# A change to a kernel

A Trainium2 kernel in Tile. Each change is traced through the code before it is run; then its result is given, and at the end why.

## The inputs

The reference program's inputs, by name, type and shape:

~~~text
x: float32 [2708, 256]
adj: int32 [2708, 2708]
L0_gnn_W: float32 [256, 256]
L0_gnn_a: float32 [512]
L0_ffn_Wg: float32 [256, 8]
L0_ffn_bg: float32 [8]
L0_ffn_W1: float32 [8, 256, 1024]
L0_ffn_b1: float32 [8, 1024]
L0_ffn_W2: float32 [8, 1024, 256]
L0_ffn_b2: float32 [8, 256]
L1_gnn_W_gcn: float32 [255, 255]
L1_gnn_W_att: float32 [256, 256]
L1_gnn_a_att: float32 [512, 1]
L1_ffn_gate_w: float32 [256, 16]
L1_ffn_gate_b: float32 [16]
L1_ffn_w1: float32 [16, 256, 512]
L1_ffn_b1: float32 [16, 512]
L1_ffn_w2: float32 [16, 512, 256]
L1_ffn_b2: float32 [16, 256]
L1_ffn_gamma: float32 [256]
L1_ffn_beta: float32 [256]
~~~

## The kernel

This version passes the check below. Parts that the changes do not touch are left out, as marked.

~~~python
import math
from contextlib import ExitStack
import concourse.bass as bass
import concourse.tile as tile
from concourse import mybir
from concourse.masks import make_identity
from concourse._compat import with_exitstack
F32 = mybir.dt.float32
F32R = mybir.dt.float32r
F8 = mybir.dt.float8e4
BF16 = mybir.dt.bfloat16
ET = mybir.EngineType
LANDED = mybir.DependencyInfo(mybir.DependencyClass.Sync, mybir.DependencyReason.DATA)
I32 = mybir.dt.int32
AF = mybir.ActivationFunctionType
OP = mybir.AluOpType
AX = mybir.AxisListType
PSUM = bass.MemoryType.PSUM
DRAM = bass.MemoryType.DRAM
P = 128
LN_EPS = 1e-5
TINY = 2.0 ** -100
MIN_NORM = 1e-15
THETA_EPS = 2.0 ** -23
LEAST = math.acosh(1.0 + THETA_EPS)
LN_TABLE = "natural_log_exp_and_others"
TANH_TABLE = "exp_and_others"
class Turns:
    def __init__(self):
        self.now, self.due = 0, []
    def start(self, piece, after=0):
        self.due.append([self.now + after, piece])
    def step(self):
        for entry in list(self.due):
            if entry[0] <= self.now:
                wait = next(entry[1], None)
                if wait is None:
                    self.due.remove(entry)
                else:
                    entry[0] = self.now + wait
        self.now += 1
    def finish(self):
        while self.due:
            self.now = max(self.now, min(entry[0] for entry in self.due))
            self.step()
# ... lines 46 to 71 left out
):
    nc = tc.nc
    ctx.enter_context(tc.manual_schedule(engines={ET.PE, ET.Activation, ET.DVE, ET.SP}))
    N, D = x.shape
    DC = D // P
    T = -(-N // P)
    TF = N // P
    TAIL = N - TF * P
    assert D == 256 and 0 < TAIL < P and T == TF + 1
    tiles = [(t, P if t < TF else TAIL) for t in range(T)]
# ... lines 82 to 84 left out
    sixes = [tiles[k:k + 6] for k in range(0, T, 6)]
    W = T * P
    RW = D + 3
    const = ctx.enter_context(tc.tile_pool(name="const", bufs=1))
    row = ctx.enter_context(tc.tile_pool(name="row", bufs=2))
    sm = ctx.enter_context(tc.tile_pool(name="scalars", bufs=1))
    dram = ctx.enter_context(tc.tile_pool(name="dram", bufs=1, space=DRAM))
    stage = {}
    def psum_stage(**tags):
        if "scope" in stage:
            stage["scope"].close()
        stage["scope"] = ExitStack()
        stage["n"] = stage.get("n", 0) + 1
        stage["pool"] = stage["scope"].enter_context(
            tc.tile_pool(name=f"psum{stage['n']}", bufs=1, space=PSUM))
        stage["tags"] = tags
    ctx.callback(lambda: stage["scope"].close())
    def ps_tile(name, tag="wide", dtype=F32):
        return stage["pool"].tile([P, 2048 // mybir.dt.size(dtype)], dtype, name=name, tag=tag,
                                  bufs=stage["tags"][tag])
    def row_tile(name, bufs):
        return row.tile([P, D], F32, name=name, tag=name, bufs=bufs)
    psum_stage(wide=2, mt=2, acc=4)
    def broadcast_rows(name, src, offset, n, queue=nc.gpsimd, pool=const):
        tl = pool.tile([P, n], F32, name=name)
        queue.dma_start(
            tl, bass.AP(tensor=src.tensor, offset=src.offset + offset, ap=[[0, P], [1, n]])
        )
        return tl
    def rows_in_chunks(name, src, pool=const, queue=nc.gpsimd):
        tl = pool.tile([P, DC, src.shape[1]], F32, name=name)
        queue.dma_start(tl, src.rearrange("(c p) f -> p c f", p=P))
        return tl
    mask_scope = ctx.enter_context(ExitStack())
    mask_t = mask_scope.enter_context(tc.tile_pool(name="mask", bufs=1)).tile(
        [P, T, W], F8, name="mask_t")
    room_scope = ExitStack()
    rooms = [room_scope.enter_context(tc.tile_pool(name=f"room{k}", bufs=1)).tile(
        [P, 4096], F32, name=f"room{k}") for k in range(2)]
    a0_scope = ExitStack()
    a0_pool = a0_scope.enter_context(tc.tile_pool(name="a0", bufs=1))
    def adj_rows(i):
        return rooms[i % 2][:, :N].bitcast(I32)
    def mask_rows(i):
        return rooms[i % 2][:, N:N + N // 2].bitcast(BF16)
    def load_adj(i, r):
        nc.sync.dma_start(adj_rows(i)[:r], adj[i * P:i * P + r, :])
    x_all = a0_pool.tile([P, T, D], F32, name="x_all")
    LAG = 4
    def load_x(t0, t1):
        nc.sync.dma_start(
            x_all[:, t0:t1, :], x[t0 * P:t1 * P, :].rearrange("(t p) d -> p t d", p=P)
        )
    def z_tile(name):
        return a0_pool.tile([P, 2 * P], F32, name=name, tag="z", bufs=LAG + 3)
# ... lines 140 to 153 left out
    ident = const.tile([P, P], F32, name="ident")
    make_identity(nc, ident)
    def filled(name, value, cols=1, dtype=F32, pool=const):
        tl = pool.tile([P, cols], dtype, name=name)
        nc.gpsimd.memset(tl, value)
        return tl
    def counted(name, pattern, base, step, cols, dtype=F32):
        tl = const.tile([P, cols], dtype, name=name)
        nc.gpsimd.iota(tl, pattern=pattern, base=base, channel_multiplier=step,
                       allow_small_or_imprecise_dtypes=True)
        return tl
    eps, x_total = filled("eps", LN_EPS), filled("x_total", 0.0, D, pool=a0_pool)
    nc.scalar.preload_act_table_set(LN_TABLE)
    w0_t = a0_pool.tile([P, DC, D + 3], F32, name="w0_t")
    for c in range(DC):
        ps = ps_tile("w0_ps")
# ... lines 170 to 174 left out
    def score_weights():
        raw = a0_pool.tile([P, DC, 2], F32, name="raw")
        for c in range(DC):
            for k in range(2):
                junk = row_tile("junk", 4)
                nc.vector.scalar_tensor_tensor(
                    junk, w0_t[:, c, :D], 1.0, a0[k], op0=OP.mult, op1=OP.mult,
                    accum_out=raw[:, c, k:k + 1])
        for k, (which, coef) in enumerate(((1, 0.2), (1, 0.8), (0, 0.8))):
            nc.scalar.activation(w0_t[:, :, D + k], raw[:, :, which], AF.Copy, scale=coef)
    count = [0]
    def stat(n, dtype=F32):
        count[0] += 1
        small = n <= 24
        return sm.tile([P, 24 if small else 48], dtype, name=f"stat{count[0]}",
                       tag="stat" if small else "stat_w", bufs=44 if small else 8)[:, :n]
    def kept(name, fill=None, cols=T):
        tl = sm.tile([P, cols], F32, name=name)
        if fill is not None:
            nc.gpsimd.memset(tl, fill)
        return tl
    def ts(a, s1, op0, s2=None, op1=None, dtype=F32):
        o = stat(a.shape[1], dtype)
        if op1 is None:
            nc.vector.tensor_scalar(o, a, s1, None, op0=op0)
        else:
            nc.vector.tensor_scalar(o, a, s1, s2, op0=op0, op1=op1)
        return o
    def tt(a, b, op, o=None):
        o = stat(a.shape[1]) if o is None else o
        nc.vector.tensor_tensor(o, a, b, op)
        return o
    def sts(a, s, op0, b, op1, o=None):
        o = stat(a.shape[1]) if o is None else o
        nc.vector.scalar_tensor_tensor(o, a, s, b, op0=op0, op1=op1)
        return o
    def recip(a):
        o = stat(a.shape[1])
        nc.vector.reciprocal(o, a)
        return o
    def newton(v, y, plus=0.0, o=None):
        h = sts(sts(v, plus, OP.add, y, OP.mult), -0.5, OP.mult, y, OP.mult)
        return sts(h, 1.5, OP.add, y, OP.mult, o)
    def rsqrt(v, o=None):
        shifted = ts(v.bitcast(I32), 1, OP.logical_shift_right, dtype=I32)
        y = ts(shifted, -1.0, OP.mult, float(0x5F3759DF), OP.add, dtype=I32).bitcast(F32)
        for _ in range(2):
            y = newton(v, y)
        return newton(v, y, o=o)
# ... lines 224 to 237 left out
    class Norm:
        def __init__(self, name):
            self.mv = kept(f"mv_{name}", 1.0, cols=2 * T).rearrange("p (t k) -> p t k", k=2)
            self.rstd = kept(f"rstd_{name}")
        def stats(self, src, t, r):
            st = row.tile([P, 6], F32, name="bn")
            nc.vector.bn_stats(st[:r], src)
            nc.vector.bn_aggr(self.mv[:r, t, :], st[:r])
        def root(self, group):
            lo, n = group[0][0], len(group)
            o = self.rstd[:, lo:lo + n]
            nc.scalar.activation(o, self.mv[:, lo:lo + n, 1], AF.Ln, bias=eps)
            nc.scalar.activation(o, o, AF.Exp, scale=-0.5)
        def mend(self, group):
            lo, n = group[0][0], len(group)
            o = self.rstd[:, lo:lo + n]
            newton(self.mv[:, lo:lo + n, 1], o, LN_EPS, o)
        def apply(self, dst, src, t, r):
            nc.vector.tensor_scalar(dst, src, self.mv[:r, t, 0:1], self.rstd[:r, t:t + 1],
                                    op0=OP.subtract, op1=OP.mult)
        def shift(self, group):
            lo, n = group[0][0], len(group)
            return sts(self.mv[:, lo:lo + n, 0], -1.0, OP.mult, self.rstd[:, lo:lo + n], OP.mult)
        def apply_s(self, dst, src, t, r, shift):
            nc.scalar.activation(dst, src, AF.Identity, scale=self.rstd[:r, t:t + 1], bias=shift[:r])
    ln_a0 = Norm("a0")
    def turn_rows(src, r, ps=None):
        if ps is None:
            ps = ps_tile("tr_ps")[:, :D].rearrange("p (c n) -> p c n", n=P)
        for c in range(DC):
            nc.tensor.transpose(ps[:, c, :r], src[:, c * P:(c + 1) * P], ident[:r, :r])
        return ps[:, :, :r]
    def project(ps, lhsT, w, r):
        for c in range(DC):
            nc.tensor.matmul(ps, lhsT[:, c, :r], w[:, c, :], start=(c == 0), stop=(c == DC - 1))
# ... lines 273 to 275 left out
    ident_bf = const.tile([P, P], BF16, name="ident_bf")
# ... lines 277 to 284 left out
    w1x = const.tile([P, DC, 2 * D], F32, name="w1x")
# ... lines 286 to 294 left out
    of_32 = const.tile([P, 1], F32, name="of_32")
# ... lines 296 to 298 left out
    def blocks_of(E):
        return (2 * N - E) // P + E
    def sums_d(name, zero=False):
        t = dram.tile([N + P, D], F32, name=name)
        if zero:
            nc.sync.dma_start(t[:TF * P, :].rearrange("(t p) d -> p t d", p=P),
                              nobody[:, :D].unsqueeze(1).to_broadcast([P, TF, D]))
            nc.sync.dma_start(t[TF * P:N, :], nobody[:TAIL, :D])
        nc.sync.dma_start(t[N:, :], nobody[:, :D])
        return t
    class Router:
        def __init__(self, layer, E, groups, w_gate, b_gate):
            self.w_gate, self.b_gate, self.E, self.layer = w_gate, b_gate, E, layer
            self.blocks = NB = blocks_of(E)
            self.rows_d = dram.tile([NB * P, RW], F32, name=f"rows_d{layer}")
            self.logits = sm.tile([P, T, E], F32, name=f"logits{layer}")
            nc.gpsimd.memset(self.logits, 0.0)
            self.hot = sm.tile([P, T, 2, E], BF16, name=f"hot{layer}")
            self.place = sm.tile([P, T, 2], I32, name=f"place{layer}")
            self.tail = sm.tile([P, T, 3], F32, name=f"tail{layer}")
# ... lines 319 to 322 left out
            self.ends = sm.tile([P, len(groups), E], F32, name=f"ends{layer}")
            nc.gpsimd.memset(self.ends, 2.0 ** 22)
            self.groups, self.xt, self.ps, self.rows, self.moves = groups, {}, {}, {}, []
        def fill(self, lo=0, hi=None):
            hi = self.blocks if hi is None else min(hi, self.blocks)
            nc.sync.dma_start(self.rows_d[lo * P:hi * P, :].rearrange("(b p) d -> p b d", p=P),
                              nobody.unsqueeze(1).to_broadcast([P, hi - lo, RW]))
        def turn(self, two):
            ps = ps_tile("tr_ps").rearrange("p (t c n) -> p t c n", c=DC, n=P)
            for q, (t, r) in enumerate(two):
                turn_rows(self.rows[t][:r, :D], r, ps[:, q])
            self.xt[two[0][0]] = ps
        def evict(self, two):
            ps = self.xt.pop(two[0][0])
            xt = row.tile([P, 2, DC, P], F32, name="xts", bufs=2)
            if two[1][1] == P:
                nc.scalar.copy(xt, ps)
            else:
                for q, (t, r) in enumerate(two):
                    nc.scalar.copy(xt[:, q, :, :r], ps[:, q, :, :r])
            for q, (t, r) in enumerate(two):
                self.xt[t] = xt[:, q]
        def gate(self, two):
            ps = ps_tile("gate_ps")[:, :2 * self.E].rearrange("p (t e) -> p t e", e=self.E)
            for q, (t, r) in enumerate(two):
                project(ps[:r, q], self.xt.pop(t), self.w_gate, r)
            self.ps[two[0][0]] = ps
        def take(self, two):
            ps = self.ps.pop(two[0][0])
            for q, (t, r) in enumerate(two):
                nc.vector.tensor_tensor(self.logits[:r, t, :], ps[:r, q], self.b_gate[:r], OP.add)
        def scratch(self, n):
            return row_tile("junk", 4)[:, :n * self.E]
        def pick(self, group, k):
            E, lo, n = self.E, group[0][0], len(group)
            hi = lo + n
            def tiled(v):
                return v.rearrange("p (t e) -> p t e", e=E)
            order = rank[E].unsqueeze(1).to_broadcast([P, n, E])
            seen = self.logits[:, lo:hi]
            if k == 0:
                self.top, first = stat(n), self.tail[:, lo:hi, 1]
                top = self.top
            else:
                rest = tiled(self.scratch(n))
                nc.vector.scalar_tensor_tensor(rest, self.hot[:, lo:hi, 0], -3e38, seen,
                                               op0=OP.mult, op1=OP.add)
                seen, top, first = rest, stat(n), stat(n)
            nc.vector.tensor_reduce(top, seen, AX.X, OP.max)
            at = tiled(self.scratch(n))
            nc.vector.tensor_tensor(at, seen, top.unsqueeze(2).to_broadcast([P, n, E]), OP.is_equal)
            nc.vector.tensor_tensor(at, at, order, OP.mult)
            nc.vector.tensor_reduce(first, at, AX.X, OP.max)
            if group[-1][1] < P:
                nc.vector.tensor_tensor(first, first, valid[:, lo:hi], OP.mult)
            nc.vector.tensor_tensor(self.hot[:, lo:hi, k], order,
                                    first.unsqueeze(2).to_broadcast([P, n, E]), OP.is_equal)
            if k == 1:
                nc.vector.tensor_tensor(self.tail[:, lo:hi, 2], self.top, top, OP.subtract)
                for t, r in group:
                    nc.gpsimd.tensor_copy(self.rows[t][:r, D:], self.tail[:r, t])
        def rank(self, group):
            E, lo, n = self.E, group[0][0], len(group)
            hot = self.hot[:, lo:lo + n]
            bank = ps_tile("rank_ps")
            ps = bank[:, :2 * n * E].rearrange("p (t k e) -> p t k e", k=2, e=E)
            sums = bank[:, 256:256 + E]
            nc.tensor.matmul(ps, tri, hot, start=True, stop=False)
            nc.tensor.matmul(ps[:, :, 1], ones_bf, hot[:, :, 0], start=False, stop=n == 1)
            for q in range(n - 1):
                m = 2 * (n - 1 - q)
                for k in range(2):
                    nc.tensor.matmul(ps[:, q + 1:].rearrange("p t k e -> p (t k) e"), ones_bf,
                                     hot[:, q, k].unsqueeze(1).to_broadcast([P, m, E]),
                                     start=False, stop=q == n - 2 and k == 1)
            for q in range(n):
                for k in range(2):
                    nc.tensor.matmul(sums, ones_bf, hot[:, q, k], start=q + k == 0,
                                     stop=q == n - 1 and k == 1)
            self.ps[lo] = ps, sums
        def number(self, group):
            E, lo, n, g = self.E, group[0][0], len(group), self.groups.index(group)
            ps, sums = self.ps.pop(lo)
            hot = self.hot[:, lo:lo + n].rearrange("p t k e -> p (t k) e")
            ps = ps.rearrange("p t k e -> p (t k) e")
            v = nc.vector
            def small(name, dtype=F32):
                return row.tile([P, E], dtype, name=name, tag=f"{name}{E}", bufs=2)
            def wide(a):
                return a.unsqueeze(1).to_broadcast([P, 2 * n, E])
            over, pages, ends = small("over"), small("pages", I32), self.ends[:, g]
            v.tensor_tensor(over, sums, self.room, OP.subtract)
            v.tensor_scalar(pages, over, 0.0, P - 1.0, op0=OP.max, op1=OP.add)
            v.tensor_scalar(pages, pages, 7, 7, op0=OP.logical_shift_right,
                            op1=OP.logical_shift_left)
            v.tensor_tensor_scan(ends, pages, pages, self.ends[:, g - 1, E - 1:] if g else 0.0,
                                 op0=OP.add, op1=OP.bypass)
            jump = small("jump")
            v.tensor_tensor(jump, ends, pages, OP.subtract)
            v.tensor_tensor(jump, jump, self.page, OP.subtract)
            at = self.scratch(2 * n).rearrange("p (t e) -> p t e", e=E)
            past = self.scratch(2 * n).rearrange("p (t e) -> p t e", e=E)
            v.tensor_tensor(past, ps, wide(self.room), OP.is_ge)
            v.tensor_tensor(at, ps, wide(self.next), OP.add)
            v.tensor_tensor(past, past, wide(jump), OP.mult)
            v.tensor_tensor(at, at, past, OP.add)
            v.tensor_tensor(at, at, hot, OP.mult)
            with nc.allow_low_precision(reason="whole numbers below 2 ** 24"):
                v.tensor_reduce(self.place[:, lo:lo + n].rearrange("p t k -> p (t k)"), at, AX.X,
                                OP.add)
            v.copy_predicated(self.page, pages, ends)
            v.tensor_tensor(self.room, pages, over, OP.subtract)
            v.tensor_tensor(self.next, self.page, self.room, OP.subtract)
            for t, r in group:
                for k in range(2):
                    ins = nc.gpsimd.indirect_dma_start(
                        out=self.rows_d[:, :], in_=self.rows[t][:r], in_offset=None,
                        out_offset=bass.IndirectOffsetOnAxis(ap=self.place[:r, t, k:k + 1],
                                                             axis=0))
                    for other in self.moves:
                        tc.declare_no_dep(ins.ins, other, reason="every row has its place")
                    self.moves.append(ins.ins)
                del self.rows[t]
        def whose(self, name):
            NB, E, G = self.blocks, self.E, len(self.groups)
            whole, each = stat(1), stat(1)
            junk = row.tile([P, G * E], F32, name="ended", tag=f"ended{E}", bufs=1)
# ... lines 450 to 460 left out
    def parts_of(name, b2):
        E = b2.shape[0]
        whole = [a0_pool.tile([P, D], F32, name="xn", bufs=4) for _ in range(2)]
        part = [a0_pool.tile([P, D], F32, name="xt", bufs=3)[:, :P].bitcast(BF16) for _ in range(3)]
# ... lines 465 to 472 left out
        res = const.tile([P, D], BF16, name=name)
# ... lines 474 to 477 left out
    class Experts:
        def __init__(self, layer, router, w1, b1, w2, func, sums, rooms):
            self.layer, self.router, self.w1, self.w2 = layer, router, w1, w2
            self.func, self.sums, self.b1 = func, sums, b1
            _, _, self.F = w1.shape
            self.FC, self.NB = self.F // P, router.blocks
            self.rooms, self.rows = [], {}
            for room in rooms:
                self.add_room(room)
        def add_room(self, room):
            n = DC * self.F
            self.rooms.append((room[:, :n].rearrange("p (c f) -> p c f", f=self.F),
                               room[:, n:].rearrange("p (c d) -> p c d", d=D)))
        def table(self, ps, name, pool):
            tl = pool.tile([1, self.NB], I32, name=f"{name}{self.layer}")
            nc.scalar.copy(tl, ps[:1])
            return tl
        def choose(self, b, table):
            self.e = nc.values_load(table[0:1, b:b + 1], engines=[ET.SP], min_val=0,
                                    max_val=self.router.E - 1)
        def load_w1(self, b):
            nc.sync.dma_start(self.rooms[b % len(self.rooms)][0], self.w1[bass.ds(self.e, 1)].rearrange(
                "o (c p) f -> p (o c) f", p=P))
        def load_w2(self, b):
            nc.sync.dma_start(self.rooms[b % len(self.rooms)][1], self.w2[bass.ds(self.e, 1)].rearrange(
                "o (c p) d -> p (o c) d", p=P))
        def load_first(self, pool):
            table = self.table(self.router.whose("early_ps"), "early", pool)
            for b in range(2):
                self.choose(b, table)
                self.load_w1(b)
                self.load_w2(b)
        def fetch(self, b):
            xg = self.pool.tile([P, RW], F32, name="xg", bufs=8)
            ins = nc.sync.dma_start(xg, self.router.rows_d[b * P:(b + 1) * P, :])
            for other in self.router.moves:
                tc.add_manual_dep(ins.ins, other.name, LANDED, reason="any group's row")
            self.rows[b] = xg
        def tables(self):
            NB, plan = self.NB, self.pool
            ps = self.router.whose("whose_ps")
            self.whose = self.table(ps, "whose", plan)
            hot = plan.tile([P, NB], F32, name=f"hot_e{self.layer}")
            nc.vector.tensor_scalar(hot, ps, of_32, None, op0=OP.is_equal)
            self.hot = plan.tile([P, NB], BF16, name=f"hot_b{self.layer}")
            nc.gpsimd.tensor_copy(self.hot, hot)
            self.mine = plan.tile([P, NB], F32, name=f"mine{self.layer}")
            nc.vector.tensor_scalar(self.mine, ps, -1.0, float(self.router.E), op0=OP.mult,
                                    op1=OP.add)
            self.bias = plan.tile([P, self.FC, NB], F32, name=f"bias{self.layer}")
            for f in range(self.FC):
                ps = ps_tile("bias_ps")
                nc.tensor.matmul(ps[:, :NB], self.b1_rows[:, f * P:(f + 1) * P], hot[:self.router.E],
                                 start=True, stop=True)
                nc.scalar.copy(self.bias[:, f, :], ps[:, :NB])
        def turn(self, b):
            xt = self.pool.tile([P, DC, P], F32, name="xg_t", bufs=2)
            nc.scalar.copy(xt, turn_rows(self.rows[b][:, :D], P))
            return xt
        def weigh(self, b):
            xg = self.rows[b]
            side, w = (self.pool.tile([P, 1], F32, name=nm, bufs=3) for nm in ("side", "w"))
            nc.vector.tensor_scalar(side, xg[:, D + 1:D + 2], self.mine[:, b:b + 1], -0.5,
                                    op0=OP.is_equal, op1=OP.add)
            nc.scalar.activation(w, xg[:, D + 2:D + 3], AF.Tanh, scale=side)
            return w
        def hidden(self, b, xt):
            ht = self.pool.tile([P, self.FC, P], F32, name="ht", bufs=2)
            w1_b = self.rooms[b % len(self.rooms)][0]
            for f in range(self.FC):
                ps = ps_tile("hid_ps")
                for c in range(DC):
                    nc.tensor.matmul(ps[:, :P], w1_b[:, c, f * P:(f + 1) * P], xt[:, c, :],
                                     start=(c == 0), stop=(c == DC - 1))
                nc.scalar.activation(ht[:, f, :], ps[:, :P], self.func,
                                     bias=self.bias[:, f, b:b + 1])
            return ht
        def outputs(self, b, ht, w):
            ps = ps_tile("out_ps", "acc")
            nc.tensor.matmul(ps[:, :D], self.hot[:96, b:b + 1].to_broadcast([96, P]),
                             b2_parts[self.layer][:96],
                             start=True, stop=False)
            for f in range(self.FC):
                nc.tensor.matmul(ps[:, :D], ht[:, f, :], self.rooms[b % len(self.rooms)][1][:, f, :],
                                 start=False, stop=(f == self.FC - 1))
            nc.vector.tensor_scalar(w, w, 0.5, 0.5, op0=OP.mult, op1=OP.add)
            yo = self.pool.tile([P, D], F32, name="yo", bufs=4)
            nc.vector.tensor_scalar(yo, ps[:, :D], w, None, op0=OP.mult)
            nc.gpsimd.indirect_dma_start(
                out=self.sums[b % len(self.sums)][:, :], in_=yo, in_offset=None,
                out_offset=bass.IndirectOffsetOnAxis(ap=self.rows.pop(b)[:, D:D + 1].bitcast(I32),
                                                     axis=0), compute_op=OP.add)
        def run(self, pool, aside=lambda: None, beside=lambda b: None):
            self.pool = pool
            self.add_room(pool.tile([P, 2 * DC * self.F], F32, name="room2"))
            self.b1_rows = pool.tile(list(self.b1.shape), F32, name=f"b1_{self.layer}")
            nc.sync.dma_start(self.b1_rows, self.b1)
            for b in range(5):
                self.fetch(b)
            self.tables()
            aside()
            xts, late = {0: self.turn(0)}, None
            for b in range(self.NB):
                if b + 2 < self.NB:
                    self.choose(b + 2, self.whose)
                    self.load_w1(b + 2)
                ht = self.hidden(b, xts.pop(b))
                if b + 1 < self.NB:
                    xts[b + 1] = self.turn(b + 1)
                if late is not None:
                    self.outputs(*late)
                if b + 2 < self.NB:
                    self.load_w2(b + 2)
                if b + 5 < self.NB:
                    self.fetch(b + 5)
                late = (b, ht, self.weigh(b))
                beside(b)
            self.outputs(*late)
    router0 = Router(0, E0, pairs, wg0, bg0)
    ln_f0 = Norm("f0")
    g_all = a0_pool.tile([P, T, D + 3], F32, name="g_all0")
    e_bc = a0_pool.tile([P, W], F32, name="e_bc")
    nc.gpsimd.memset(g_all[:, TF, D:], 0.0)
    nc.gpsimd.memset(g_all[:, TF, D:D + 1], TINY)
    KT = TAIL + 1
    xts, accs, zs, mts = {}, {}, {}, {}
    def front(t, r):
        xn = a0_pool.tile([P, D], F32, name="xn", bufs=4)
# ... lines 606 to 608 left out
        ps = turn_rows(xn[:r], r)
        yield 1
        xt = a0_pool.tile([P, D], F32, name="xt", bufs=3).rearrange("p (c n) -> p c n", n=P)
        nc.scalar.copy(xt[:, :, :r], ps)
        yield 1
        ps = ps_tile("h_ps", "acc")
        project(ps[:r, :D + 3], xt, w0_t, r)
        yield 1 if t < TF else 2
        nc.scalar.activation(g_all[:r, t, D:], ps[:r, D:D + 3], AF.Exp)
        nc.scalar.activation(g_all[:r, t, :D], ps[:r, :D], AF.Copy, scale=g_all[:r, t, D:D + 1])
# ... lines 619 to 621 left out
    def front_mean():
        ps = ps_tile("total_ps", "acc")[:, :DC * 32].rearrange("p (c n) -> p c n", n=32)
        for c in range(DC):
            nc.tensor.matmul(ps[:, c], x_total[:, c * P:(c + 1) * P], ones_f, start=True, stop=True)
        total = a0_pool.tile([P, DC, 32], F32, name="total")
        yield 1
        nc.scalar.copy(total, ps)
        yield 1
        mean = ps_tile("mean_ps", "acc")
        project(mean[:32, :D], total, w0_t[:, :, :D], 32)
        yield 1
        nc.scalar.activation(g_all[:32, TF, :D], mean[:32, :D], AF.Copy, scale=TINY / N)
    def front_spread(pair):
        ps = ps_tile("e_ps", "acc")
        for k, (t, r) in enumerate(pair):
            nc.tensor.transpose(ps[:, k * P:k * P + r],
                                g_all[:r, t, D + 2:D + 3].to_broadcast([r, P]), ident[:r, :r])
        yield 1
        lo = pair[0][0] * P
        n = (len(pair) - 1) * P + pair[-1][1]
        nc.vector.tensor_copy(e_bc[:, lo:lo + n], ps[:, :n])
    def mask_turn(i, r, part):
        ps = ps_tile("mt_ps", "mt", BF16).rearrange("p (c n) -> p c n", n=P)
        for k, (c, w) in enumerate(tiles[8 * part:8 * part + 8]):
            nc.tensor.transpose(ps[:w, k, :r], mask_rows(i)[:r, c * P:c * P + w], ident_bf[:r, :r])
        mts[i, part] = ps
    def mask_keep(i, r, part):
        ps, cs = mts.pop((i, part)), tiles[8 * part:8 * part + 8]
        full = sum(w == P for _, w in cs)
        lo = cs[0][0]
        nc.scalar.copy(mask_t[:, lo:lo + full, i * P:i * P + r], ps[:, :full, :r],
                       saturate=False)
        if full < len(cs):
            nc.scalar.copy(mask_t[:TAIL, TF, i * P:i * P + r], ps[:TAIL, full, :r], saturate=False)
    def mask_tile(i, r, first, turn, keep):
        nc.vector.tensor_scalar(mask_rows(i)[:r], adj_rows(i)[:r], 0.0, None, op0=OP.is_gt)
        if i + 2 < T:
            load_adj(*tiles[i + 2])
        yield first
        for part in range(3):
            mask_turn(i, r, part)
            yield keep
            mask_keep(i, r, part)
            yield turn - keep
    def weigh(pair, j):
        k = P if j < TF else KT
        lo, n = pair[0][0] * P, (len(pair) - 1) * P + pair[-1][1]
        zr = a0_pool.tile([P, 2 * P], F32, name="zr", bufs=3)
        nc.scalar.activation(zr[:k, :n], e_bc[:k, lo:lo + n], AF.Relu, bias=minus_one[:k],
                             scale=g_all[:k, j, D + 1:D + 2])
        z = z_tile("z")
        nc.vector.scalar_tensor_tensor(z[:k, :n], zr[:k, :n], 1.0, mask_t[:k, j, lo:lo + n],
                                       op0=OP.add, op1=OP.mult)
        zs[pair[0][0], j] = z
    def gather(pair, j):
        k = P if j < TF else KT
        z = zs.pop((pair[0][0], j))
        for q, (i, r) in enumerate(pair):
            if j == 0:
                accs[i] = ps_tile("att_ps", "acc")
            nc.tensor.matmul(accs[i][:r, :D + 1], z[:k, q * P:q * P + r], g_all[:k, j, :D + 1],
                             start=(j == 0), stop=(j == TF))
    def close0(pair, ahead, behind):
        for i, r in pair:
            ps = accs.pop(i)
            ri = row.tile([P, 1], F32, name="rinv")
# ... lines 688 to 697 left out
        for t, r in pair:
            router0.rows[t] = a0_pool.tile([P, RW], F32, name="xr", bufs=6)
# ... lines 700 to 718 left out
    experts0 = Experts(0, router0, L0_ffn_W1, L0_ffn_b1, L0_ffn_W2, AF.Gelu, sums0, rooms)
    def mask_first(k):
        yield from mask_tile(*tiles[k], 1, 2, 1)
# ... lines 722 to 726 left out
    def read_tile():
        group = next(g for g in firsts if g[0][0] <= read <= g[-1][0])
        ln_a0.stats(x_all[:group[read - group[0][0]][1], read, :], *group[read - group[0][0]])
        if read == group[-1][0]:
            turns.start(deviations(group))
    def deviations(group):
        ln_a0.root(group)
        yield 1
        ln_a0.mend(group)
    START = T - 1
    for step in range(START + T * len(pairs)):
        for _ in range(fills.get(step, 0)):
# ... lines 739 to 746 left out
        if step < T:
            turns.start(front(*tiles[step]))
        if step == T:
            turns.start(front_mean())
        if step == START:
            sums0 += [sums_d(f"sums0_{k}", zero=k == 1) for k in range(2)]
        if step >= START:
            k, j = divmod(step - START, T)
            weigh(pairs[k], j)
            late.append((pairs[k], j))
            if len(late) > LAG:
                gather(*late.pop(0))
            if j == LAG - 1 and k > 0:
                turns.start(close0(pairs[k - 1], LAG, 3), 3)
            if k + 1 < len(pairs) and j in (0, 11):
                nxt = pairs[k + 1]
                if j // 11 < len(nxt):
                    turns.start(mask_tile(*nxt[j // 11], 4, 4, 3))
            if j == 8 and k in (1, 2):
                b2_parts.append(parts_of(f"b2_{k - 1}", (L0_ffn_b2, L1_ffn_b2)[k - 1]))
            if k == len(pairs) - 1 and j == 14:
                experts0.load_first(sm)
        turns.step()
    for last in late:
        gather(*last)
    turns.start(close0(pairs[-1], 0, 0))
    turns.finish()
    a0_scope.close()
    psum_stage(wide=5, acc=3)
    def load_combined(pool):
        w_gcn = pool.tile([P, DC, D], F32, name="w_gcn")
        w_gcn_t = pool.tile([P, DC, D], F32, name="w_gcn_t")
        att_x = pool.tile([P, DC, D + 1], F32, name="att_x")
        nc.gpsimd.memset(w_gcn, 0.0)
        nc.sync.dma_start(w_gcn[1:P, 0, 1:], L1_gnn_W_gcn[0:P - 1, :])
        nc.sync.dma_start(w_gcn[:, 1, 1:], L1_gnn_W_gcn[P - 1:D - 1, :])
        nc.sync.dma_start(att_x[:, :, :D], L1_gnn_W_att.rearrange("(c p) f -> p c f", p=P))
        a1_j = broadcast_rows("a1_j", L1_gnn_a_att, D, D, nc.sync, pool)
        return w_gcn, w_gcn_t, att_x, a1_j
    def combine_weights(w_gcn, w_gcn_t, att_x, a1_j):
        for c in range(DC):
            junk = row_tile("junk", 4)
            nc.vector.scalar_tensor_tensor(junk, att_x[:, c, :D], 1.0, a1_j, op0=OP.mult,
                                           op1=OP.mult, accum_out=att_x[:, c, D:])
            nc.gpsimd.tensor_copy(w1x[:, c, :D - 1], w_gcn[:, c, 1:])
            ps = ps_tile("w1_ps")
            for o in range(DC):
                nc.tensor.transpose(ps[:, o * P:(o + 1) * P], w_gcn[:, o, c * P:(c + 1) * P],
                                    ident)
            nc.scalar.copy(w_gcn_t[:, c, :], ps[:, :D])
        for c in range(DC):
            ps = ps_tile("w1_ps")
            for m in range(DC):
                nc.tensor.matmul(ps[:, :D + 1], w_gcn_t[:, m, c * P:(c + 1) * P],
                                 att_x[:, m, :], start=(m == 0), stop=(m == DC - 1))
            nc.scalar.copy(w1x[:, c, D - 1:], ps[:, :D + 1])
    with tc.tile_pool(name="experts0", bufs=1) as pool:
        l1_weights = load_combined(pool)
        experts0.run(pool, lambda: combine_weights(*l1_weights))
    room_scope.close()
    stage.pop("scope").close()
    acc_scope = ExitStack()
    acc_pool = acc_scope.enter_context(tc.tile_pool(name="psum_acc", bufs=1, space=PSUM))
    def acc_tile():
        return acc_pool.tile([P, 512], F32, name="att_ps", tag="acc", bufs=3)
    psum_stage(tr=2, u=3)
    side = mask_scope.enter_context(tc.tile_pool(name="side", bufs=1))
    h_all = side.tile([P, T, D + 1], F32, name="h_all1")
    nc.gpsimd.memset(h_all[:, TF, :], 0.0)
    att_scope = ExitStack()
    att = att_scope.enter_context(tc.tile_pool(name="att1", bufs=1))
    halves = [att.tile([P, T, D + 2], F32R, name=f"half{k}") for k in range(2)]
# ... lines 819 to 821 left out
    HALF = T // 2
    wide_masks = {}
    def widen(i, part):
        m = att.tile([P, HALF, P], F32R, name="wide_mask", bufs=4)
        src = mask_t[:, part * HALF:(part + 1) * HALF, i * P:(i + 1) * P]
        if part:
            nc.gpsimd.tensor_copy(m, src)
        else:
            nc.scalar.copy(m, src)
        wide_masks[i, part] = m
    ln_a1 = Norm("a1")
    c0, scale, p_all, p_scale = kept("c0", 1.0), kept("scale"), kept("p_all"), kept("p_scale")
    norms = kept("norms", 1.0, 2 * T).rearrange("p (k t) -> p k t", k=2)
    def fetch_rows(tl, src, group):
        full = [t for t, r in group if r == P]
        if full:
            lo = full[0] * P
            nc.sync.dma_start(tl[:, :len(full)], src[lo:lo + len(full) * P, :].rearrange(
                "(t p) d -> p t d", p=P))
        if len(full) < len(group):
            nc.sync.dma_start(tl[:TAIL, len(full)], src[TF * P:N, :])
    x_d = dram.tile([N, D], F32, name="x_d")
    def keep_rows(src, pair):
        if pair[1][1] == P:
            lo = pair[0][0] * P
            nc.sync.dma_start(x_d[lo:lo + 2 * P, :].rearrange("(t p) d -> p t d", p=P), src)
        else:
            for q, (t, r) in enumerate(pair):
                nc.sync.dma_start(x_d[t * P:t * P + r, :], src[:r, q])
    def project1(pair):
        xa = h_all[:, pair[0][0]:pair[0][0] + 2, :D]
        xb = side.tile([P, 2, D], F32, name="xp", bufs=4)
# ... lines 854 to 856 left out
        if pair[1][1] == P:
            nc.gpsimd.tensor_tensor(xa, xa, xb, OP.add)
        else:
            for q, (t, r) in enumerate(pair):
                nc.gpsimd.tensor_tensor(xa[:r, q], xa[:r, q], xb[:r, q], OP.add)
        yield 1
        keep_rows(xa, pair)
        for q, (t, r) in enumerate(pair):
            ln_a1.stats(xa[:r, q], t, r)
        yield 1
# ... lines 867 to 869 left out
        xp = [side.tile([P, RW], F32, name="xr", bufs=14)[:, :D] for _ in pair]
# ... lines 871 to 873 left out
        ps = ps_tile("tr_ps", "tr").rearrange("p (t c n) -> p t c n", c=DC, n=P)
# ... lines 875 to 878 left out
        xt = row.tile([P, 2, DC, P], F32, name="xts", bufs=2)
# ... lines 880 to 897 left out
    def minus(v):
        nc.vector.tensor_scalar(v[..., 1:], v[..., :1].bitcast(F32), -1.0, None, op0=OP.mult)
    def factors1(lo, n):
# ... lines 901 to 914 left out
        part = sts(wx, LEAST, OP.max, recip(ts(wx, MIN_NORM, OP.max)), OP.mult)
# ... lines 916 to 925 left out
        if hi == T:
# ... lines 927 to 932 left out
            for half in last:
                minus(half[:32])
    def split(t, r, src, by):
        nc.scalar.activation(halves[0][:r, t, :D], src, AF.Copy, scale=by)
        nc.vector.scalar_tensor_tensor(halves[1][:r, t, :D], src, by,
                                       halves[0][:r, t, :D].bitcast(F32),
                                       op0=OP.mult, op1=OP.subtract)
    def split_h(lo, hi):
        for t, r in tiles[lo:hi]:
            split(t, r, h_all[:r, t, :D], p_scale[:r, t:t + 1])
    def sum_up(i, j):
        k = P if j < TF else KT
        if i not in accs:
            accs[i] = acc_tile()
        for half_k in halves:
            nc.tensor.matmul(accs[i][:, :D + 2], wide_masks[i, j // HALF][:k, j % HALF, :],
                             half_k[:k, j, :], start=(j == 0 and half_k is halves[0]),
                             stop=(j == TF and half_k is halves[1]))
    def add_h(mean, lo, hi):
        for t, r in tiles[lo:hi]:
            nc.tensor.matmul(mean[:32, :D], scale[:r, t:t + 1].to_broadcast([r, 32]),
                             h_all[:r, t, :D], start=t == 0, stop=t == TF)
# ... lines 955 to 957 left out
    FIRST = 12
    for k in range(len(pairs) + 11):
        if k < len(pairs):
            turns.start(project1(pairs[k]))
        turns.step()
# ... lines 963 to 971 left out
    turns.finish()
    psum_stage(wide=5)
    mean = ps_tile("mean_ps")
    for j in range(FIRST):
        for i in range(2):
# ... lines 977 to 989 left out
    emb_sq, sig_sq = kept("emb_sq", 1.0), kept("sig_sq", 32.0)
    router1 = Router(1, E1, sixes, wg1, bg1)
    router1.fill()
    sums1 = [sums_d(f"sums1_{k}", zero=k == 1) for k in range(2)]
    x1 = emb
    ln_f1, ln_y = Norm("f1"), Norm("y")
    def finish1(t, r):
        ps = accs.pop(t)
        inv = row.tile([P, 2], F32, name="inv")
        nc.vector.reciprocal(inv[:r], ps[:r, D:D + 2])
        ri, ni = inv[:, :1], inv[:, 1:]
        lo, ex = (side.tile([P, D], F32, name=nm, bufs=2) for nm in ("lo", "ex"))
# ... lines 1002 to 1010 left out
        nc.scalar.activation(ex[:r, 1:], emb[:r, t, 1:], AF.Square, accum_out=emb_sq[:r, t:t + 1])
        group = next((g for g in sixes if g[-1][0] == t), None)
        if group is not None:
            turns.start(points1(group), 1)
    def log_of(w):
        bits = ts(w.bitcast(I32), 2.0 ** -23 * math.log(2.0), OP.mult,
                  -(127 - 0.043) * math.log(2.0), OP.add)
        for _ in range(2):
            e = stat(w.shape[1])
            nc.scalar.activation(e, bits, AF.Exp)
            yield 2
            part = tt(tt(w, e, OP.subtract), recip(tt(w, e, OP.add)), OP.mult)
            bits = sts(part, 2.0, OP.mult, bits, OP.add)
            yield 1
        return bits
    def points1(group):
        lo, n = group[0][0], len(group)
        hi = lo + n
        xq = []
        for k in range(0, n, 2):
            xp = side.tile([P, 2, D], F32, name="xp", bufs=4)
            fetch_rows(xp, x_d, group[k:k + 2])
            xq += [xp[:, 0], xp[:, 1]]
        sq = emb_sq[:, lo:hi]
        v = stat(2 * n)
# ... lines 1036 to 1043 left out
        inward = ts(inward, 0.5, OP.mult)
        yield 1
        for q, (t, r) in enumerate(group):
            nc.scalar.activation(emb[:r, t, 1:], emb[:r, t, 1:], AF.Tanh, scale=inward[:r, q:q + 1])
            nc.scalar.activation(row_tile("junk", 4)[:r, 1:], emb[:r, t, 1:], AF.Square, scale=0.5,
                                 bias=half[:r], accum_out=sig_sq[:r, t:t + 1])
            yield 1
        yield 1
        y = rsqrt(sig_sq[:, lo:hi])
        s_n, e = tt(sig_sq[:, lo:hi], y, OP.mult), stat(n)
        nc.scalar.activation(e, s_n, AF.Exp)
        yield 1
        ie = recip(e)
        out_half = sts(tt(e, ie, OP.subtract), 0.25, OP.mult, y, OP.mult)
        cosh = ts(tt(e, ie, OP.add), 0.5, OP.mult)
        for q, (t, r) in enumerate(group):
            by = out_half[:r, q:q + 1]
            nc.gpsimd.tensor_scalar(xq[q][:r, 1:], xq[q][:r, 1:], by, None, op0=OP.add)
            nc.gpsimd.tensor_scalar(x1[:r, t, 0:1], xq[q][:r, 0:1], cosh[:r, q:q + 1], None,
                                    op0=OP.add)
        yield 2
        for q, (t, r) in enumerate(group):
            nc.vector.scalar_tensor_tensor(x1[:r, t, 1:], emb[:r, t, 1:], out_half[:r, q:q + 1],
                                           xq[q][:r, 1:], op0=OP.mult, op1=OP.add)
            ln_f1.stats(x1[:r, t, :], t, r)
            yield 1
        dev = ln_f1.rstd[:, lo:hi]
        rsqrt(ts(ln_f1.mv[:, lo:hi, 1], LN_EPS, OP.add), dev)
        shift = ln_f1.shift(group)
        yield 1
        for q, (t, r) in enumerate(group):
            router1.rows[t] = side.tile([P, RW], F32, name="xr", bufs=14)
            ln_f1.apply_s(router1.rows[t][:r, :D], x1[:r, t, :], t, r, shift[:, q:q + 1])
            nc.sync.dma_start(sums1[0][t * P:t * P + r, :], router1.rows[t][:r, :D])
            if q % 2:
                turns.start(logits1(group[q - 1:q + 1]), 4)
                yield 1
        yield 11
        router1.pick(group, 0)
        yield 1
        router1.pick(group, 1)
        yield 8
        router1.rank(group)
        yield 3
        router1.number(group)
    def logits1(two):
        router1.turn(two)
        yield 2
        router1.evict(two)
        yield 2
        router1.gate(two)
        yield 2
        router1.take(two)
    for i in range(2, T):
        for part in range(4):
            for j in range(T * part // 4, T * (part + 1) // 4):
                sum_up(i, j)
            if i == 2 and part == 0:
                for old in range(2):
                    turns.start(finish1(*tiles[old]), old)
            if part == 0 and i + 1 < T:
                widen(i + 1, 0)
                widen(i + 1, 1)
            turns.step()
        turns.start(finish1(*tiles[i]))
    att_scope.close()
    rooms1 = [ctx.enter_context(tc.tile_pool(name=f"room1_{k}", bufs=1)).tile(
        [P, 2048], F32, name=f"room1_{k}") for k in range(2)]
    experts1 = Experts(1, router1, L1_ffn_w1, L1_ffn_b1, L1_ffn_w2, AF.Relu, sums1, rooms1)
    experts1.load_first(sm)
    turns.finish()
    stage.pop("scope").close()
    acc_scope.close()
    psum_stage(wide=5, acc=3)
    gamma_beta = ctx.enter_context(tc.tile_pool(name="gamma_beta", bufs=1))
    gamma = broadcast_rows("gamma", L1_ffn_gamma, 0, D, pool=gamma_beta)
    beta = broadcast_rows("beta", L1_ffn_beta, 0, D, pool=gamma_beta)
    def add_beta(b):
        if 4 <= b < 4 + T:
            t, r = tiles[b - 4]
            nc.gpsimd.tensor_tensor(x1[:r, t, :], x1[:r, t, :], beta[:r], OP.add)
    with tc.tile_pool(name="experts1", bufs=1) as pool:
        experts1.run(pool, beside=add_beta)
    psum_stage(wide=8)
    y_all = mask_t.rearrange("p t w -> p (t w)").bitcast(F32)[:, :2 * T * D].rearrange(
        "p (k t d) -> p k t d", k=2, d=D)
    for chunk in chunks:
        lo = chunk[0][0]
        for k in range(2):
            fetch_rows(y_all[:, k, lo:lo + len(chunk)], sums1[k], chunk)
    def last1(chunk):
        ys = [ps_tile("y_ps")[:, :D] for _ in chunk]
        for q, (t, r) in enumerate(chunk):
            for k in range(2):
                nc.tensor.matmul(ys[q][:r], ident[:r, :r], y_all[:r, k, t], start=k == 0, stop=k == 1)
        yield 1
        for q, (t, r) in enumerate(chunk):
            ln_y.stats(ys[q][:r], t, r)
        ln_y.root(chunk)
        yield 1
        ln_y.mend(chunk)
        shift = ln_y.shift(chunk)
        for q, (t, r) in enumerate(chunk):
            y = y_all[:r, 0, t]
            ln_y.apply_s(y, ys[q][:r], t, r, shift[:, q:q + 1])
            nc.gpsimd.tensor_tensor(y, y, gamma[:r], OP.mult)
        yield 1
        for q, (t, r) in enumerate(chunk):
            nc.vector.tensor_tensor(x1[:r, t, :], x1[:r, t, :], y_all[:r, 0, t], OP.add)
            nc.sync.dma_start(out[t * P:t * P + r, :], x1[:r, t, :])
    nc.scalar.preload_act_table_set(LN_TABLE)
    turns = Turns()
    for chunk in chunks:
        turns.start(last1(chunk))
        turns.step()
    turns.finish()
_INS = [
    "x", "adj", "L0_gnn_W", "L0_gnn_a", "L0_ffn_Wg", "L0_ffn_bg", "L0_ffn_W1", "L0_ffn_b1",
    "L0_ffn_W2", "L0_ffn_b2", "L1_gnn_W_gcn", "L1_gnn_W_att", "L1_gnn_a_att", "L1_ffn_gate_w",
    "L1_ffn_gate_b", "L1_ffn_w1", "L1_ffn_b1", "L1_ffn_w2", "L1_ffn_b2", "L1_ffn_gamma",
    "L1_ffn_beta",
]
def kernel(**inputs):
# ... lines 1167 to 1173 left out
    for name in _INS:
        a = _np.ascontiguousarray(_np.asarray(inputs[name]))
        arrays[f"in_{name}_dram"] = a
        args.append(nc.dram_tensor(f"in_{name}_dram", a.shape, _mybir.dt.from_np(a.dtype),
                                   kind="ExternalInput").ap())
    args.append(nc.dram_tensor("out_0_dram", inputs["x"].shape, _mybir.dt.float32,
# ... lines 1180 to 1185 left out
~~~

## The check

Each version is built for the chip and then run in the instruction-level simulator with its race detector on. The run must end, and the outputs must be finite and agree with the reference within bounds. A version can fail by a data race, a semaphore race, a deadlock, NaN or inf, wrong values, a read of memory that it has not written, or a refusal by the build. The simulator fills memory that was never written with NaN and refuses most reads of bytes that still belong to an earlier tile. Tile gives a tile its slot at its first write; tiles of one tag take their slots in the order in which the code first writes them, while other ready work may be reordered; a deadlock over slots is found when the kernel is built.

## Change 1, to the kernel above

~~~diff
--- before.py
+++ after.py
@@ -570,10 +570,10 @@
         def run(self, pool, aside=lambda: None, beside=lambda b: None):
             self.pool = pool
             self.add_room(pool.tile([P, 2 * DC * self.F], F32, name="room2"))
+            for b in range(5):
+                self.fetch(b)
             self.b1_rows = pool.tile(list(self.b1.shape), F32, name=f"b1_{self.layer}")
             nc.sync.dma_start(self.b1_rows, self.b1)
-            for b in range(5):
-                self.fetch(b)
             self.tables()
             aside()
             xts, late = {0: self.turn(0)}, None
@@ -801,8 +801,7 @@
                                  att_x[:, m, :], start=(m == 0), stop=(m == DC - 1))
             nc.scalar.copy(w1x[:, c, D - 1:], ps[:, :D + 1])
     with tc.tile_pool(name="experts0", bufs=1) as pool:
-        l1_weights = load_combined(pool)
-        experts0.run(pool, lambda: combine_weights(*l1_weights))
+        experts0.run(pool, lambda: combine_weights(*load_combined(pool)))
     room_scope.close()
     stage.pop("scope").close()
     acc_scope = ExitStack()
@@ -1018,7 +1017,7 @@
         for _ in range(2):
             e = stat(w.shape[1])
             nc.scalar.activation(e, bits, AF.Exp)
-            yield 2
+            yield 1
             part = tt(tt(w, e, OP.subtract), recip(tt(w, e, OP.add)), OP.mult)
             bits = sts(part, 2.0, OP.mult, bits, OP.add)
             yield 1
@@ -1047,8 +1046,8 @@
             nc.scalar.activation(emb[:r, t, 1:], emb[:r, t, 1:], AF.Tanh, scale=inward[:r, q:q + 1])
             nc.scalar.activation(row_tile("junk", 4)[:r, 1:], emb[:r, t, 1:], AF.Square, scale=0.5,
                                  bias=half[:r], accum_out=sig_sq[:r, t:t + 1])
-            yield 1
-        yield 1
+            if q % 2:
+                yield 1
         y = rsqrt(sig_sq[:, lo:hi])
         s_n, e = tt(sig_sq[:, lo:hi], y, OP.mult), stat(n)
         nc.scalar.activation(e, s_n, AF.Exp)
@@ -1058,15 +1057,21 @@
         cosh = ts(tt(e, ie, OP.add), 0.5, OP.mult)
         for q, (t, r) in enumerate(group):
             by = out_half[:r, q:q + 1]
-            nc.gpsimd.tensor_scalar(xq[q][:r, 1:], xq[q][:r, 1:], by, None, op0=OP.add)
-            nc.gpsimd.tensor_scalar(x1[:r, t, 0:1], xq[q][:r, 0:1], cosh[:r, q:q + 1], None,
-                                    op0=OP.add)
+            if group is sixes[-1]:
+                nc.scalar.activation(xq[q][:r, 1:], xq[q][:r, 1:], AF.Identity, bias=by)
+                nc.scalar.activation(x1[:r, t, 0:1], xq[q][:r, 0:1], AF.Identity,
+                                     bias=cosh[:r, q:q + 1])
+            else:
+                nc.gpsimd.tensor_scalar(xq[q][:r, 1:], xq[q][:r, 1:], by, None, op0=OP.add)
+                nc.gpsimd.tensor_scalar(x1[:r, t, 0:1], xq[q][:r, 0:1], cosh[:r, q:q + 1], None,
+                                        op0=OP.add)
         yield 2
         for q, (t, r) in enumerate(group):
             nc.vector.scalar_tensor_tensor(x1[:r, t, 1:], emb[:r, t, 1:], out_half[:r, q:q + 1],
                                            xq[q][:r, 1:], op0=OP.mult, op1=OP.add)
             ln_f1.stats(x1[:r, t, :], t, r)
-            yield 1
+            if q % 2:
+                yield 1
         dev = ln_f1.rstd[:, lo:hi]
         rsqrt(ts(ln_f1.mv[:, lo:hi, 1], LN_EPS, OP.add), dev)
         shift = ln_f1.shift(group)
@@ -1077,14 +1082,13 @@
             nc.sync.dma_start(sums1[0][t * P:t * P + r, :], router1.rows[t][:r, :D])
             if q % 2:
                 turns.start(logits1(group[q - 1:q + 1]), 4)
-                yield 1
         yield 11
         router1.pick(group, 0)
         yield 1
         router1.pick(group, 1)
-        yield 8
+        yield 6
         router1.rank(group)
-        yield 3
+        yield 2
         router1.number(group)
     def logits1(two):
         router1.turn(two)
@@ -1095,8 +1099,8 @@
         yield 2
         router1.take(two)
     for i in range(2, T):
-        for part in range(4):
-            for j in range(T * part // 4, T * (part + 1) // 4):
+        for part in range(6):
+            for j in range(T * part // 6, T * (part + 1) // 6):
                 sum_up(i, j)
             if i == 2 and part == 0:
                 for old in range(2):
@@ -1116,15 +1120,17 @@
     acc_scope.close()
     psum_stage(wide=5, acc=3)
     gamma_beta = ctx.enter_context(tc.tile_pool(name="gamma_beta", bufs=1))
-    gamma = broadcast_rows("gamma", L1_ffn_gamma, 0, D, pool=gamma_beta)
-    beta = broadcast_rows("beta", L1_ffn_beta, 0, D, pool=gamma_beta)
+    last = {}
     def add_beta(b):
-        if 4 <= b < 4 + T:
-            t, r = tiles[b - 4]
-            nc.gpsimd.tensor_tensor(x1[:r, t, :], x1[:r, t, :], beta[:r], OP.add)
+        if b == 2:
+            for name, src in (("gamma", L1_ffn_gamma), ("beta", L1_ffn_beta)):
+                last[name] = broadcast_rows(name, src, 0, D, nc.sync, gamma_beta)
+        if 6 <= b < 6 + T:
+            t, r = tiles[b - 6]
+            nc.gpsimd.tensor_tensor(x1[:r, t, :], x1[:r, t, :], last["beta"][:r], OP.add)
     with tc.tile_pool(name="experts1", bufs=1) as pool:
         experts1.run(pool, beside=add_beta)
-    psum_stage(wide=8)
+    psum_stage(wide=5, acc=3)
     y_all = mask_t.rearrange("p t w -> p (t w)").bitcast(F32)[:, :2 * T * D].rearrange(
         "p (k t d) -> p k t d", k=2, d=D)
     for chunk in chunks:
@@ -1132,7 +1138,8 @@
         for k in range(2):
             fetch_rows(y_all[:, k, lo:lo + len(chunk)], sums1[k], chunk)
     def last1(chunk):
-        ys = [ps_tile("y_ps")[:, :D] for _ in chunk]
+        banks = [ps_tile("y_ps") for _ in chunk[::2]]
+        ys = [banks[q // 2][:, q % 2 * D:(q % 2 + 1) * D] for q in range(len(chunk))]
         for q, (t, r) in enumerate(chunk):
             for k in range(2):
                 nc.tensor.matmul(ys[q][:r], ident[:r, :r], y_all[:r, k, t], start=k == 0, stop=k == 1)
@@ -1146,11 +1153,17 @@
         for q, (t, r) in enumerate(chunk):
             y = y_all[:r, 0, t]
             ln_y.apply_s(y, ys[q][:r], t, r, shift[:, q:q + 1])
-            nc.gpsimd.tensor_tensor(y, y, gamma[:r], OP.mult)
-        yield 1
-        for q, (t, r) in enumerate(chunk):
-            nc.vector.tensor_tensor(x1[:r, t, :], x1[:r, t, :], y_all[:r, 0, t], OP.add)
-            nc.sync.dma_start(out[t * P:t * P + r, :], x1[:r, t, :])
+            nc.gpsimd.tensor_tensor(y, y, last["gamma"][:r], OP.mult)
+        yield 1
+        for two in (chunk[k:k + 2] for k in range(0, len(chunk), 2)):
+            ps = ps_tile("out_ps", "acc")
+            for q, (t, r) in enumerate(two):
+                for k, part in enumerate((x1[:r, t, :], y_all[:r, 0, t])):
+                    nc.tensor.matmul(ps[:r, q * D:(q + 1) * D], ident[:r, :r], part,
+                                     start=k == 0, stop=k == 1)
+            for q, (t, r) in enumerate(two):
+                nc.scalar.copy(y_all[:r, 1, t], ps[:r, q * D:(q + 1) * D])
+                nc.sync.dma_start(out[t * P:t * P + r, :], y_all[:r, 1, t])
     nc.scalar.preload_act_table_set(LN_TABLE)
     turns = Turns()
     for chunk in chunks:
~~~

### Trace

1. The hunks in order.
 - `run`: the five `fetch` calls move ahead of the `b1_rows` tile and its DMA (SP order, pool tags `xg` and `b1_`).
 - `experts0.run`: `load_combined` moves into the `aside` lambda, after `tables()`.
 - `log_of` and `points1`: fewer or shorter yields, so the program order on PE, ACT, DVE and SP changes. Tags concerned include `stat`, `junk`, `xp`, `xr`, `xts` and PSUM `wide`.
 - The last of the `sixes` adds its offsets on ACT instead of Pool.
 - The three `logits1` of a group start in one step.
 - Attention loop: six parts a tile instead of four.
 - `gamma`, `beta`: loaded on SP at `b == 2`; the beta add starts at `b == 6`.
 - Last stage: PSUM tags 5+3, two `ys` to a bank, the final add on PE, eviction by ACT into `y_all[:, 1]`.

2. Sizes. `mask_tile` has three parts of eight tiles, so 17 <= T <= 24. `adj_rows` and `mask_rows` need 1.5N <= 4096, so N <= 2730 and T <= 22. `project1` reads `pair[1]`, so T is even: 18, 20 or 22. For T = 22 the `sixes` hold 6, 6, 6 and 4 tiles. Where an exact T is needed below, 22 is taken as the largest case.

3. `run` order. SP now issues fetches 0 to 4, then b1, and in layer 0 the `load_combined` DMAs after `tables()`. Can a fetch wait on something behind it on SP? A fetch waits for `router.moves`, which are Pool scatters already issued. `tables` reads `b1_rows` after its DMA. The `w_gcn` DMA waits for a Pool memset, which needs nothing later on SP. `combine_weights` receives the returned tuple, so its arguments exist first. `xg` has 8 slots for 5 tiles. This closes.

4. Parts. `range(T * part // 6, T * (part + 1) // 6)` with T = 22 gives 0-2, 3-6, 7-10, 11-13, 14-17, 18-21, so every j appears once, with j = 0 first and j = TF last. Start and stop flags are intact. `widen(i + 1, ...)` is issued in part 0, six steps before its first reader.

5. `logits1` timing. Let s be the step in which the group's rows are applied. All three pieces get `after=4`: turn at s+4, evict at s+6, gate at s+8, take at s+10. `points1` then does `yield 11`, so `pick(group, 0)` runs at s+11. Are all `logits` written before `pick`? Yes, one step earlier; without that, zeros from the memset would be used.

6. `xts` slots. `evict` does `row.tile(..., name="xts", bufs=2)`, and a six-group now issues three evictions at s+6. Formerly evictions came at 6, 7, 8 and gates at 8, 9, 10, with gate 1 ahead of evict 3 in step 8. Now evict 3 on ACT waits for gate 1, which PE issues two steps later. Is there a cycle?
 - ACT stands at evict 3. PE must reach gate 1 through the `sum_up` matmuls of steps s+7 and s+8.
 - Those read `wide_masks` copied at least six steps earlier (by s+2 for a tile beginning at s+8), hence, for the half copied on ACT, ahead of evict 3; the other half is copied on Pool, outside the manual order. `halves` was completed before.
 - An `acc` slot for tile i is that of tile i-3, whose `finish1` began at tile i-2, twelve steps before. Its yields are partly left out; the printed read `nc.vector.reciprocal(inv[:r], ps[:r, D:D + 2])` comes at its start.
 - Gate 1 needs only evict 1, which is ahead of evict 3. Once gate 1 reads, slot 0 frees, evict 3 runs, and gate 3 follows.
 The wait points forward but does not close a cycle in the loop.

7. The loop's end is the exception to test. `experts1.load_first(sm)` puts `early_ps` on PE before any remaining gates. If evict 3 of the third group fell in the last two loop steps, PE would meet `early_ps` before gate 1, and `whose` may wait on DVE. Taking step 0 as part 0 of tile 18, the last loop step is 23. The printed yields from `inward` to s sum to 1+3+1+2+3+1 = 11, the start adds 1, and one `log_of` would add 4. The rest of `finish1` and `points1` is left out, so s+6 is 22 plus whatever the unseen yields add beyond those 4. Two or more extra unseen yields put evict 3 after `load_first`. Even otherwise DVE must also be stuck behind ACT work later than evict 3. This remains a possibility, not a finding.

8. PSUM `wide=5` there: three `tr_ps`, then three `gate_ps` after the evictions. The third gate may wait for a `tr_ps` whose eviction is issued earlier or is freed as in step 6. With evict 3 unfinished, one `tr_ps` plus three gates is four banks, under five.

9. `stat`, `xp`, `xr`. The groups of six now begin 36 steps apart instead of 24 (the last group, of four, 24 instead of 16), and each generator is shorter, so there is less overlap. `out_half` lives through one `yield 1`, one `yield 2` and the pair loop, while its own group makes few stats; the next `rsqrt` comes after its last use. `xr` has 14 slots against six a group. `number` still follows `rank`.

10. ACT offsets. `AF.Identity, bias=by` computes in + by, equal to the Pool add. `bias` is [r, 1] and fp32. `group is sixes[-1]` holds by identity, because `finish1` picks `group` out of `sixes`. The Trainium skill's ScalarE page gives out = func(scale * in + bias).

11. `last = {}`. `for last in late` used the name earlier and is finished. `factors1` also ran earlier; its defining lines are left out. `add_beta` fills both keys at b = 2, before the read at b = 6. NB = (2N - E)//P + E is at least about 2TF, 42 for T = 22, and the last add is at b = 27. Every tile gets beta.

12. Last stage. Two `ys` share a bank: q = 0 runs start, stop, then q = 1 starts. The Trainium skill's PSUM page says `first_mm` clears bits and not data, and q = 0 has finished accumulating, so its sum stays. `out_ps` follows the same order. Banks total 5+3 = 8. `chunks` is left out; the passing code held a whole chunk in 8 banks, so a chunk needs at most 4 now. If two chunks exceed five banks, PE waits for `apply_s` of the older, which depends on `root` and `mend` and on no later PE work.

13. Final add. PE reads `x1` and `y_all[:, 0]` through `ident[:r, :r]`, as `ys` already does with `y_all`. `y_all[:r, 1, t]` is overwritten by ACT after its own `ys` matmul, which the normalisation depends on and Tile tracks; the out DMA reads it after. Each `acc` bank is freed by ACT copies printed right behind its matmuls. DVE and ACT reads sharing a bank lie in one tile, which Tile serialises. `emb`'s declaration is left out.

14. Weighing. The riskiest access is the third `xts` write. It is closed by `gate` reading the first `xts` on PE with only earlier-fed `sum_up` work ahead; the residual doubt is the coincidence with `load_first`. No value, race or space fault was found, so the forecast is a pass.

Verdict before the run: it passes the check (chance of passing: 81 in 100).

### Result

The version passed the check.

## Why change 1 passed

A near version deadlocked:

~~~text
DeadlockException: Deadlock detected!
Tile y_ps_14321 (needed by I-14326, InstMatmult from kernel.py::1144) is waiting for a slot of tag 'wide' of pool 'psum6' (bufs=5); all of that tag's slots are held by y_ps_14279, y_ps_14280, y_ps_14281, y_ps_14282, y_ps_14320.
If the tiles on a line above must be live at the same time, raise bufs= for their tag or give some of them another tag.
  line 1194, in kernel: with _tile.TileContext(nc) as tc:
~~~

From that version to this one:

~~~diff
--- before.py
+++ after.py
@@ -1139,5 +1139,6 @@
             fetch_rows(y_all[:, k, lo:lo + len(chunk)], sums1[k], chunk)
     def last1(chunk):
-        ys = [ps_tile("y_ps")[:, :D] for _ in chunk]
+        banks = [ps_tile("y_ps") for _ in chunk[::2]]
+        ys = [banks[q // 2][:, q % 2 * D:(q % 2 + 1) * D] for q in range(len(chunk))]
         for q, (t, r) in enumerate(chunk):
             for k in range(2):
@@ -1155,6 +1156,5 @@
             nc.gpsimd.tensor_tensor(y, y, last["gamma"][:r], OP.mult)
         yield 1
-        for two in (chunk[:2], chunk[2:]):
-            lo = two[0][0] if two else 0
+        for two in (chunk[k:k + 2] for k in range(0, len(chunk), 2)):
             ps = ps_tile("out_ps", "acc")
             for q, (t, r) in enumerate(two):
~~~

The place that could most easily have broken is `last1` with only five `wide` banks. The new final add makes ACT run `nc.scalar.copy(y_all[:r, 1, t], ...)`, which waits for PE's `out_ps` matmuls.

The near version gave every tile a bank. Its message shows four `y_ps` of one chunk plus y_ps_14320 holding all five slots. Counting printed tiles and instructions, the 41 ids from 14279 to 14320 fit the second and third chunks (likely).

In that version PE stands at I-14326 until the second chunk's `apply_s` frees a bank. On ACT that `apply_s` follows the first chunk's copies. Those need `out_ps` matmuls which PE issues after I-14326. With PE and ACT in manual order, this closes a cycle.

`banks = [ps_tile("y_ps") for _ in chunk[::2]]` halves the need: a four-tile chunk takes two banks, and two adjacent chunks take four of five. The third chunk's second bank waits at most for the first chunk's `apply_s`, printed earlier on ACT and dependent on no later PE work. Two accumulations in one bank are safe because each finishes before the next starts, and the Trainium skill's PSUM page says `first_mm` clears bits, not data. The parent had `wide=8`, room for two four-tile chunks, and no ACT copy waiting on PE.

On a chip. No chip run of this version is shown, and a pass in the simulator leaves that open.

The trace in hindsight. Step 12 decided the case but closed it with a false reason. It says an excess over five banks is harmless because `apply_s` depends "on no later PE work". In the near version it does, through ACT order: the second chunk's `apply_s` stands behind the first chunk's `out_ps` copies, whose matmuls follow the third chunk's `ys` on PE. The pass rests on two banks a chunk, four for adjacent chunks.

Step 14 is false in naming "the third `xts` write" as the riskiest access; the near run deadlocked over `y_ps`. Step 9 is false in a detail: `out_half` is made after the `yield 1` that follows `nc.scalar.activation(e, s_n, AF.Exp)`, so it lives only through the `yield 2` and the pair loop.

Step 7's doubt about `load_first` rested on left-out yields of `finish1` and `points1`; the pass settles that no build deadlock arises there. Step 12's chunk length was only bounded, because `chunks` is left out; the message points to four.

To carry over. When a software-pipelined stage with manually ordered engines gains an ACT copy that waits on PE, count the PSUM banks of neighbouring chunks and follow each bank's release through ACT's order, not only through its data dependencies.
